# A change to a kernel

A Trainium2 kernel in raw Bass. Each change is traced through the code before it is run; then its result is given, and at the end why.

## The inputs

From the reference program:

~~~python
kernel_name = 'mk_seq_postln_d1_jaxref_r4_309a5f'
~~~

The reference program's inputs, by name, type and shape:

~~~text
L0_attn_x: float32 [8, 512, 256]
L0_attn_in_proj_w: float32 [512, 256]
L0_attn_in_proj_b: float32 [512]
L0_attn_conv_w: float32 [256, 1, 4]
L0_attn_conv_b: float32 [256]
L0_attn_bc_w: float32 [32, 256]
L0_attn_bc_b: float32 [32]
L0_attn_dt_w: float32 [256, 256]
L0_attn_dt_b: float32 [256]
L0_attn_A_log: float32 [256, 16]
L0_attn_D: float32 [256]
L0_attn_out_w: float32 [256, 256]
L0_attn_out_b: float32 [256]
L0_attn_ln_g: float32 [256]
L0_attn_ln_b: float32 [256]
L0_ffn_router_weight: float32 [8, 256]
L0_ffn_router_bias: float32 [8]
L0_ffn_gate_up_proj: float32 [8, 1024, 256]
L0_ffn_gate_up_proj_bias: float32 [8, 1024]
L0_ffn_down_proj: float32 [8, 256, 512]
L0_ffn_down_proj_bias: float32 [8, 256]
~~~

## The kernel

This version passes the check below. Parts that the changes do not touch are left out, as marked.

~~~python
from contextlib import ExitStack
import numpy as np
import concourse.bass as bass
from concourse import mybir
F32 = mybir.dt.float32
F32R = mybir.dt.float32r
BF16 = mybir.dt.bfloat16
U32 = mybir.dt.uint32
I32 = mybir.dt.int32
ALU = mybir.AluOpType
ACT = mybir.ActivationFunctionType
AX = mybir.AxisListType
P = 128
SEQS, LEN, D = 8, 512, 256
TOKENS = SEQS * LEN
STATE, TAPS = 16, 4
HALVES = D // P
CHPG = P // STATE
GROUPS = D // CHPG
SLOTS = STATE
TT = LEN // P
EPS = 1e-5
E, TOPK, INNER = 8, 4, 512
ALPHA, LIMIT = 1.702, 7.0
TOP = ALPHA * LIMIT / (1.0 + float(np.exp(-ALPHA * LIMIT)))
TILE = 512
SUBS = TILE // P
ROW = 272
COL_TOKEN, COL_WEIGHT = D, D + 1
QUEUE = TOKENS + TILE
CH = INNER // P
KD = D // P
W_GU, W_D, W_B = KD * 2 * INNER, CH * D, 2 * CH + D
W_ALL = W_GU + W_D + W_B
class Seq:
    def __init__(self, half, off):
        self.off, self.half = off, half
        self.n = 2 * half + off
        self.p = off % 2
        self.use = half + off // 2
    def at(self, d):
        return Seq(self.half, self.off + d)
class Round:
# ... lines 44 to 52 left out
        self.last = like == Round.LAST
# ... lines 54 to 58 left out
    def block(self, name):
        start = sum(len(Round(Seq(0, i), i).blocks()) for i in range(Round.FIRST, self.like))
        k = start + self.blocks().index(name)
        return k % 2, k // 2 + 1
ROUNDS = [Round(Seq(0, i), i) for i in range(Round.FIRST, Round.LAST + 1)]
def constants():
    p = np.arange(P)
    col = np.arange(P)
    c = {}
    c["pick"] = (p[:, None] < STATE) & (col[None, :] == CHPG * p[:, None] + CHPG - 1)
    c["b_or_c"] = p[:, None] // STATE == np.arange(2)[None, :]
    c["ident"] = p[:, None] == col[None, :]
    c["before"] = p[:, None] < col[None, :]
    c["ones"] = np.ones((P, P))
    e = np.arange(E)
    c["lower"] = np.broadcast_to(e[None, :] < e[:, None], (P, E, E))
# ... lines 75 to 81 stand in the diff
EARLY, EARLY_SEQS = 6, 5
assert EARLY_SEQS * LEN * TOPK - E * (TILE - 1) > (EARLY - 1) * TILE
TILES = TOKENS * TOPK // TILE + E
PLANNED = TILES + 2
CONSTANTS = constants()
class Steps:
# ... lines 88 to 93 left out
    def step(self, ins):
        self.k += 1
        k = self.k
        ins.then_inc(self.sem, 1)
        yield
        self.eng.wait_ge(self.sem, self.base + k)
# ... lines 100 to 102 left out
        for c in list(chains):
            if next(c, "end") == "end":
                chains.remove(c)
NW = 2 * D + D + D + 2 * STATE
# ... lines 107 to 113 stand in the diff
def build(nc, ctx, ins, out):
    def sem(name):
        return ctx.enter_context(nc.semaphore(name))
    def sb(name, *shape, dt=F32, at=ctx):
        return at.enter_context(nc.sbuf_tensor(name, [P, *shape], dt))
    def part(tensor, at, *shape):
        n = int(np.prod(shape))
        letters = "abc"[:len(shape)]
        text = f"p ({' '.join(letters)}) -> p {' '.join(letters)}"
        return tensor[:, at:at + n].rearrange(text, **dict(zip(letters, shape)))
    def ps(name, cols, at=ctx):
        return at.enter_context(nc.psum_tensor(name, [P, cols], F32))
    queues = nc.dram_tensor("queues", [E * QUEUE + TILE, ROW], F32).ap()
    total = nc.dram_tensor("total", [TOKENS + TILE, D], F32).ap()
    bc_rows = nc.dram_tensor("bc_rows", [2, STATE, 2, LEN], F32).ap()
# ... lines 129 to 133 left out
    small = sb("small", sum(int(np.prod(shape)) for _, *shape in SMALL))
    at, small_parts = 0, {}
    for name, *shape in SMALL:
        small_parts[name] = part(small, at, *shape)
        at += int(np.prod(shape))
    (ident, raw_rate, b_bc, b_or_c, b_in, b_conv, b_dt, skip, tap, wr, lower, upper, slot, c_queue, c_spill, token,
     ln_g, ln_b, b_router) = small_parts.values()
    FIRST_COLS = sum(int(np.prod(shape)) for _, *shape in FIRST_SMALL)
    scrap = sb("scrap", 3)
    neg_half = sb("neg_half", TT)
    expert_i = sb("expert_i", PLANNED, dt=I32)
    row_i = sb("row_i", PLANNED, dt=I32)
    base_i = sb("base_i", E, dt=I32)
    pairs_i = sb("pairs_i", 1, dt=I32)
# ... lines 148 to 150 left out
    first_rows = sb("first_rows", SUBS, ROW)
    rows = [sb(f"rows{i}", TT, ROW) for i in range(2)]
    pad = sb("pad", SUBS, ROW)
    expo = sb("expo", HALVES, LEN)
    rest = sb("rest", HALVES, LEN)
# ... lines 156 to 158 left out
    top = sb("top", TT)
    ex = sb("ex", TT, E)
    den = sb("den", 2, TT)
    place = sb("place", TT, E)
    spot = sb("spot", TT, TOPK, E)
    spot_sum = sb("spot_sum", TT, TOPK)
    index = [sb(f"index{i}", TT * TOPK, dt=U32) for i in range(2)]
    used_i = sb("used_i", E, dt=I32)
    first_tok = [sb(f"first_tok{i}", SUBS, dt=U32) for i in range(2)]
    tok = [sb(f"tok{i}", SUBS, dt=U32) for i in range(2)]
    share = [sb(f"share{i}", SUBS) for i in range(2)]
    one = ctx.enter_context(ExitStack())
    IN, DT_, OUT, BC = 0, 2 * D, 3 * D, 4 * D
    taps = sb("taps", HALVES * TAPS, P, at=one)
    set_up = sb("set_up", 2 * P + D, at=one)
    c_before, ones_f, b_out = set_up[:, 0:P], set_up[:, P:2 * P], set_up[:, 2 * P:2 * P + D]
    reorder = sb("reorder", P, at=one)
    table = sb("table", 1, at=one)
    rate_t = sb("rate_t", HALVES, P, at=one)
    rate = sb("scan_rate", HALVES, STATE, at=one)
    skip_w = sb("skip_w", HALVES, P, at=one)
    A = KD * LEN
    xt = part(first_raw, 0, KD, LEN)
    xpad = part(first_raw, 2 * A, HALVES, TAPS - 1 + LEN)
    relu = part(first_raw, A, HALVES, LEN)
    xc = [sb(f"xc{i}", HALVES, LEN, at=one) for i in range(2)]
    sg = [sb(f"sg{i}", HALVES, LEN, at=one) for i in range(2)]
    RING, AHEAD = 4, 6
    SKEW = 14
    bc = [part(tile, SKEW, 2, 2, LEN).bitcast(F32) for tile in (first_wh, first_wl)]
    bc += [part(sb(f"bc{i}", 4 * LEN + 16, at=one), SKEW, 2, 2, LEN) for i in range(2, RING)]
    bc_out = sb("bc_out", LEN, at=one)
    b_bc2 = sb("b_bc2", 1, at=one)
    b_rest = sb("b_rest", D, at=one)
    b_part = sb("b_part", D, dt=BF16, at=one)
    dt = [sb(f"dt{i}", HALVES, LEN, at=one) for i in range(2)]
    decay = [sb(f"decay{i}", 2, LEN, at=one) for i in range(AHEAD)]
    state = [sb(f"state{i}", 2, LEN, at=one) for i in range(4)]
    read = sb("read", 4, 2, LEN, at=one)
    w = sb("w", KD, NW, at=one)
    before = sb("before", P, dt=BF16, at=one)
# ... lines 200 to 206 stand in the diff
    squares = sb("squares", TT, D, dt=BF16, at=one)
    neg_mean = sb("neg_mean", 2, TT, at=one)
    neg_16th = sb("neg_16th", 2, TT, at=one)
    norm_c = sb("norm_c", 3, TT, at=one)
    rstd = sb("rstd", 2, TT, at=one)
    x1t = sb("x1t", KD, LEN, at=one)
    logp = x1t
    cmp = sb("cmp", TT, E, E, at=one)
    last_stats = sb("last_stats", TT, 6, at=one)
    last_mv = sb("last_mv", 2, TT, 2, at=one)
    last_neg = sb("last_neg", 2, TT, at=one)
    pone = ctx.enter_context(ExitStack())
    p_bank = [ps(f"p_bank{i}", 512, at=pone) for i in range(2)]
    p_u = ps("p_u", HALVES * LEN, at=pone)
    p_bu = ps("p_bu", 2 * LEN, at=pone)
    p_y = [ps(f"p_y{i}", LEN, at=pone) for i in range(2)]
# ... lines 223 to 235 left out
    s_normed1, s_scaled, s_x1 = (sem(n) for n in ("s_normed1", "s_scaled", "s_x1"))
    s_offset, s_t, s_less = sem("s_offset"), sem("s_t"), sem("s_less")
    s_route, s_rexp, s_chosen, s_index = (sem(n) for n in ("s_route", "s_rexp", "s_chosen", "s_index"))
    s_last_stats, s_last_mv, s_last_eps, s_last_rstd, s_last_z = (
        sem(n) for n in ("s_last_stats", "s_last_mv", "s_last_eps", "s_last_rstd", "s_last_z"))
    s_table = sem("s_table")
    s_scrap = sem("s_scrap")
    s_left = sem("s_left")
# ... lines 244 to 250 stand in the diff
    first_loads.append((small[:, 0:FIRST_COLS], ins["small"][:, 0:FIRST_COLS]))
    loads = [(w[:, k, DT_:NW], ins["weights"][k, :, DT_:NW]) for k in range(KD)]
    loads += [(reorder[:, :], ins["pick"]), (small[:, FIRST_COLS:], ins["small"][:, FIRST_COLS:]),
              (set_up[:, :], ins["set_up"])]
    FIRST_SETUP, SETUP = 16 * len(first_loads), 16 * len(loads)
    def after(eng, s, n):
        if not isinstance(n, int) or n > 0:
# ... lines 258 to 264 left out
    def of_state(t, which):
        return row_of(t, which).unsqueeze(1).broadcast_to([P, HALVES, LEN])
    def halves_done(s, t):
        return HALVES * (SLOTS * s.n + t + 1)
    def flat(ap):
        return ap.rearrange("p a b -> p (a b)")
    def full(eng, r, name):
        bank, n = r.block(name)
        eng.wait_ge(bank_full[bank], n)
        return p_bank[bank], bank_read[bank]
    c_tile, past = part(flat(expo[:, :, :]), 0, PLANNED, E), part(flat(expo[:, :, :]), PLANNED * E, 2, PLANNED, E)
# ... lines 276 to 280 left out
    one.close()
# ... lines 282 to 323 left out
    def make_padding(dve):
        dve.memset(pad[:, :, :], 0.0).then_inc(s_ends, 1)
        dve.wait_ge(s_ends, 1)
        dve.tensor_copy(pad[:, :, COL_TOKEN].bitcast(I32), c_spill[:, :]).then_inc(s_ends, 1)
# ... lines 328 to 376 left out
    def copy_weights(act, t, part):
# ... lines 378 to 382 left out
        at = slice(part * GU // 2, (part + 1) * GU // 2) if part < 2 else slice(GU, NWE)
        act.activation(wh[t.p][:, at], raw_w[t.p][:, at], ACT.Copy).then_inc(s_wh, 1)
    def rest_of_weights(dve, t, part):
        dve.wait_ge(s_wh, 3 * t.n + 1 + part)
# ... lines 387 to 390 left out
        at = slice(part * GU // 2, (part + 1) * GU // 2) if part < 2 else slice(GU, NWE)
        last = dve.tensor_tensor(wl[t.p][:, at], raw_w[t.p][:, at], wh[t.p][:, at].bitcast(F32), ALU.subtract)
        if part > 0:
            last.then_inc(s_wl, 1)
    def transpose_tile(pe, t):
        pe.wait_ge(s_rows[t.p], 16 * (t.use + 1))
        after(pe, s_xl, KD * t.n)
        for k in range(KD):
            for a in range(SUBS):
                mm = pe.transpose(p_x[k][:, a * P:(a + 1) * P], xq[t.p][:, a, k * P:(k + 1) * P], ident[:, :])
            mm.then_inc(s_tr, 1)
    AHEAD_OF_LOOP = CH
    def up_projection(pe, t, i):
# ... lines 404 to 408 left out
        for to, at in ((p_g[i % 2], i * P), (p_up[i % 2], INNER + i * P)):
            for k in range(KD):
                c = k * 2 * INNER + at
                for m, (w, v) in enumerate(((wh, xh), (wh, xl), (wl, xh))):
                    mm = pe.matmul(to[:, :], w[t.p][:, c:c + P], v[t.p][:, k, :],
                                   start=(k == 0 and m == 0), stop=(k == KD - 1 and m == 2))
        mm.then_inc(s_gu, 1)
# ... lines 416 to 434 left out
    def copy_product(act, t, i):
# ... lines 436 to 438 left out
        act.activation(ah[:, i, :], a_v[i % 2][:, :], ACT.Copy).then_inc(s_ah, 1)
    def copy_tile(act, t, k):
# ... lines 441 to 443 left out
        act.activation(xh[t.p][:, k, :], p_x[k][:, :], ACT.Copy).then_inc(s_xh, 1)
# ... lines 445 to 452 left out
    def copy_tokens(dve, t):
# ... lines 454 to 456 left out
        dve.tensor_copy(tokens_of(t)[:, :], xq[t.p][:, :, COL_TOKEN].bitcast(I32)).then_inc(s_tok, 1)
    def copy_share(act, t, expert):
        act.wait_ge(s_rows[t.p], 16 * (t.use + 1))
        act.activation(share[t.p][:, :], xq[t.p][:, :, bass.ds(expert + COL_WEIGHT, 1)].rearrange("p a b -> p (a b)"),
                       ACT.Copy).then_inc(s_share, 1)
# ... lines 462 to 479 left out
    def write_spare_rows(sp):
        sp.dma_start(queues[E * QUEUE:, :].rearrange("(p a) c -> p a c", a=SUBS), pad[:, :, :]).then_inc(s_pad, 16)
        sp.dma_start(total[TOKENS:, :].rearrange("(p a) d -> p a d", a=SUBS), pad[:, :, 0:D]).then_inc(s_spare, 16)
    def write_ends(sp, some):
        for e in some:
            row = sp.value_load(base_i[0:1, e:e + 1], min_val=e * QUEUE, max_val=e * QUEUE + TOKENS)
            sp.dma_start(queues[bass.ds(row, TILE), :].rearrange("(p a) c -> p a c", a=SUBS), pad[:, :, :]).then_inc(s_pad, 16)
    def pe_stage1(pe):
# ... lines 488 to 491 left out
        def order_rate():
            pe.wait_ge(s_const, SETUP)
            for h in range(HALVES):
                mm = pe.transpose(p_y[h][0:STATE, 0:P], raw_rate[:, STATE * h:STATE * (h + 1)], ident[:, :])
            mm.then_inc(s_order, 1)
        def place_rate():
            pe.wait_ge(s_set_act, 1)
            for h in range(HALVES):
                for a in reversed(range(CHPG)):
                    shift = CHPG - 1 - a
                    mm = pe.matmul(p_u[0:P - shift, STATE * h:STATE * (h + 1)], reorder[0:STATE, shift:P],
                                   rate_t[0:STATE, h, STATE * a:STATE * (a + 1)], start=(a == CHPG - 1), stop=(a == 0),
                                   skip_group_check=True)
            mm.then_inc(s_order, 1)
# ... lines 506 to 509 left out
        def product(out, weight, rhs, stop=True):
            for k in range(KD):
                mm = pe.matmul(out, weight(k), rhs(k), start=(k == 0), stop=(k == KD - 1 and stop))
# ... lines 513 to 520 left out
        def convolve(r, h, some):
# ... lines 522 to 528 left out
            for j in some:
                mm = pe.matmul(p_bank[b][:, :], taps[:, TAPS * h + j, :], xpad[:, h, j:j + LEN],
                               start=(j == 0), stop=(j == TAPS - 1))
            if TAPS - 1 in some:
                mm.then_inc(bank_full[b], 1)
# ... lines 534 to 538 left out
        def sum_states(s, t):
            n = SLOTS * s.n + t
            if t == 0:
                after(pe, s_y, s.n)
                for h in range(HALVES):
                    pe.matmul(p_y[h][:, :], skip_w[:, h, :], xc[s.p][:, h, :], start=True, stop=False)
            pe.wait_ge(s_read, n + 1)
            for h in range(HALVES):
                mm = pe.matmul(p_y[h][:, :], ident[:, :], read[:, t % 4, h, :], start=False, stop=(t == SLOTS - 1))
            mm.then_inc(s_added, 1)
        def project_out(r, b):
# ... lines 550 to 553 left out
            for i in range(2):
# ... lines 555 to 560 left out
                mm = pe.matmul(to, ident[:, :], x[:, 2 * b + i, :], start=False, stop=True)
            mm.then_inc(done, 1)
        def transpose_rows(r, k):
            bank, done = block(r, f"tr{k}")
# ... lines 565 to 571 stand in the diff
            for k in range(KD):
                src, n = r.block(f"tr{k}")
                pe.wait_ge(bank_read[src], n)
            for t in range(TT):
                for k in range(KD):
                    mm = pe.matmul(bank[:, t * E:(t + 1) * E], x1t[:, k, t * P:(t + 1) * P], wr[:, k, :],
                                   start=(k == 0), stop=(k == KD - 1))
            mm.then_inc(done, 1)
        def count(r):
            bank, done = block(r, "cnt")
            pe.wait_ge(s_chosen, r.s.at(-2).n + 1)
            pe.matmul(bank[:, 0:(TT + 1) * E], before[:, :], flat(chosen[:, :, :]), start=True, stop=False,
                      skip_group_check=True)
            for t in range(TT):
                n = TT - t
                mm = pe.matmul(bank[:, (t + 1) * E:(TT + 1) * E], ones[:, :],
                               chosen[:, t:t + 1, :].broadcast_to([P, n, E]), start=False, stop=(t == TT - 1),
                               skip_group_check=True)
            mm.then_inc(done, 1)
        for r in ROUNDS:
            for t in range(SLOTS):
# ... lines 593 to 623 left out
                if r.a and t in (5, 6):
                    half = TAPS // 2 * (t - 5)
# ... lines 626 to 640 left out
    def act_stage1(act):
# ... lines 642 to 652 left out
        def rate_exp():
            act.wait_ge(s_order, 2)
            act.activation(flat(rate[:, :, :]), p_u[:, 0:GROUPS], ACT.Exp).then_inc(s_set_act, 1)
# ... lines 656 to 668 left out
        def silu(r):
# ... lines 670 to 673 left out
            if r.like == Round.FIRST:
                act.activation(table[:, :], table[:, :], ACT.Copy).then_inc(s_silu, 1)
            else:
                act.activation(flat(xc[s.p][:, :, :]), flat(xc[s.p][:, :, :]), ACT.Silu).then_inc(s_silu, 1)
        def silu_gate(r):
# ... lines 679 to 682 left out
            act.activation(flat(sg[s.p][:, :, :]), flat(sg[s.p][:, :, :]), ACT.Silu).then_inc(s_sg, 1)
# ... lines 684 to 689 left out
        def softplus_exp(r):
# ... lines 691 to 693 left out
            act.activation(flat(expo[:, :, :]), flat(expo[:, :, :]), ACT.Exp, scale=-1.0).then_inc(s_exp, 1)
            store_bc(r)
            act.wait_ge(s_exp, s.n + 1)
            act.activation(flat(rest[:, :, :]), flat(expo[:, :, :]), ACT.Identity, bias=1.0).then_inc(s_t, 1)
            if r.like > Round.FIRST:
                act.wait_ge(s_t, s.n + 1)
                act.activation(flat(rest[:, :, :]), flat(rest[:, :, :]), ACT.Identity, bias=1.0, scale=-1.0).then_inc(s_less, 1)
        def softplus_log(r):
            if r.d:
                full(act, r, "rt")
            act.activation(flat(logp[:, :, :]), flat(expo[:, :, :]), ACT.Ln, bias=1.0).then_inc(s_log, 1)
# ... lines 705 to 713 left out
        def decays(s, t):
# ... lines 715 to 717 left out
            for h in range(HALVES):
                act.activation(decay[(SLOTS * s.n + t) % AHEAD][:, h, 1:LEN], dt[s.p][:, h, 1:LEN], ACT.Exp, scale=rate[:, h, t:t + 1])\
                   .then_inc(s_decay, 1)
        def load_x(r):
            s = r.s
            after(act, s_residual, s.n)
            act.dma_start(x[:, :, :], ins["x"][bass.ds(s.n, 1), :, :].rearrange("s (t p) d -> (s p) t d", p=P))\
               .then_inc(s_x, 16)
        def start_total(r):
# ... lines 727 to 733 stand in the diff
                t = 2 * b + i
                last = act.activation(z[:, t, :], bank[:, i * D:(i + 1) * D], ACT.Copy, accum_out=row_sum[:, 0, t:t + 1])
            last.then_inc(done, 1)
        def variance(r, which):
# ... lines 738 to 744 left out
            act.activation(neg_16th[:, which, :], row_sum[:, which, :], ACT.Copy, scale=-1.0 / (16 * D))
            act.activation(neg_mean[:, which, :], row_sum[:, which, :], ACT.Copy, scale=-1.0 / D).then_inc(s_mean, 1)
# ... lines 747 to 751 left out
        def apply_norm(s, which, to, done):
            act.wait_ge(s_rstd, 2 * s.n + which + 1)
            for t in range(TT):
                last = act.activation(to[:, t, 0:D], z[:, t, :], ACT.Identity, bias=neg_mean[:, which, t:t + 1],
                                      scale=rstd[:, which, t:t + 1])
            last.then_inc(done, 1)
# ... lines 758 to 764 stand in the diff
            act.activation(x1t[:, k, :], bank[:, :], ACT.Copy).then_inc(done, 1)
        def router_exp(r):
            s = r.s.at(-2)
            act.wait_ge(s_rexp, 2 * s.n + 1)
            act.activation(flat(ex[:, :, :]), flat(ex[:, :, :]), ACT.Exp).then_inc(s_rexp, 1)
        DECAYS = {0: (2,), 1: (3,), 2: (4, 5), 3: (6,), 4: (7, 8), 5: (9, 10), 6: (11,), 9: (12,), 10: (13,),
                  12: (14,), 13: (15,)}
        for r in ROUNDS:
            for t in range(SLOTS):
# ... lines 774 to 789 left out
                if r.a and t == 7:
                    store_conv(r, 1)
                    silu(r)
                    if r.b:
                        silu_gate(ROUNDS[ROUNDS.index(r) - 1])
# ... lines 795 to 798 left out
                if r.b and not r.a and t == 7:
                    silu_gate(ROUNDS[ROUNDS.index(r) - 1])
# ... lines 801 to 858 left out
    def dve_setup(dve):
# ... lines 860 to 862 left out
        for i in range(HALVES * TAPS):
            dve.tensor_scalar(taps[:, i, :], ident[:, :], tap[:, i // TAPS, i % TAPS:i % TAPS + 1], None, ALU.mult)
# ... lines 865 to 867 left out
        steps = Steps(dve, s_raw, 0, 10)
        steps.then(dve.tensor_tensor(b_bc[:, :], b_bc[:, :], b_or_c[:, :], ALU.mult))
        dve.tensor_reduce(b_bc2[:, :], b_bc[:, :], AX.X, ALU.add).then_inc(s_set_dve, 1)
        dve.wait_ge(s_const, SETUP)
        steps.then(dve.tensor_tensor(b_rest[:, :], b_out[:, :], ln_b[:, :], ALU.subtract))
        steps.then(dve.memset(b_parts[:, :], 0.0))
        for i in range(3):
# ... lines 875 to 877 left out
            steps.then(dve.scalar_tensor_tensor(b_parts[:, :], b_part[:, :], ident[:, i:i + 1], b_parts[:, :],
                                                ALU.mult, ALU.add))
    def dve_setup_rest(dve):
# ... lines 881 to 885 left out
        dve.tensor_copy(before[:, :], c_before)
        dve.tensor_copy(ones[:, :], ones_f)
        dve.memset(scrap[:, 2:3], 0.0).then_inc(s_left, 1)
# ... lines 889 to 894 stand in the diff
        for i in range(AHEAD):
            last = dve.memset(decay[i][:, :, 0:1], 0.0)
        last.then_inc(s_set_dve, 1)
# ... lines 898 to 900 left out
    def dve_stage1(dve):
        dve_setup(dve)
        def softplus_rest(r):
            s = r.s.at(1)
            dve.wait_ge(s_t, s.n + 1)
            dve.scalar_tensor_tensor(flat(rest[:, :, :]), flat(rest[:, :, :]), -1.0, flat(expo[:, :, :]),
                                     ALU.add, ALU.subtract).then_inc(s_rest, 1)
        def add_log(r):
            s = r.s.at(1)
            dve.wait_ge(s_log, s.n + 1)
            dve.tensor_tensor(flat(relu[:, :, :]), flat(relu[:, :, :]), flat(logp[:, :, :]), ALU.add).then_inc(s_sum, 1)
        def scan_inputs(r):
# ... lines 913 to 915 left out
            dve.tensor_tensor(flat(dt[s.p][:, :, :]), flat(relu[:, :, :]), flat(rest[:, :, :]),
                              ALU.subtract if r.like == Round.FIRST else ALU.add).then_inc(s_dt, 1)
        def drive(r):
# ... lines 919 to 922 left out
            dve.tensor_tensor(p_u[:, :], flat(dt[s.p][:, :, :]), flat(xc[s.p][:, :, :]), ALU.mult).then_inc(s_u, 1)
# ... lines 924 to 931 left out
        def scan(s, t, h):
# ... lines 933 to 936 left out
            dve.tensor_tensor_scan(state[t % 4][:, h, :], decay[(SLOTS * s.n + t) % AHEAD][:, h, :], p_bu[:, h * LEN:(h + 1) * LEN],
                                   0.0, ALU.mult, ALU.add).then_inc(s_state, 1)
# ... lines 939 to 945 left out
        def residual(r):
            s = r.s.at(-1)
            dve.wait_ge(s_scaled, s.n + 1)
            for t in range(TT):
                last = dve.scalar_tensor_tensor(z[:, t, :], z[:, t, :], 1.0, x[:, t, :], ALU.mult, ALU.add,
                                                accum_out=row_sum[:, 1, t:t + 1])
            last.then_inc(s_residual, 1)
        def last_moments(which, source):
# ... lines 954 to 961 left out
            dve.tensor_scalar(last_mv[:, which, :, 1], last_mv[:, which, :, 1], EPS, None, ALU.add)
            dve.tensor_scalar(last_neg[:, which, :], last_mv[:, which, :, 0], -1.0, None, ALU.mult).then_inc(s_last_eps, 1)
            dve.wait_ge(s_last_eps, which + 1)
        def last_norm1(r):
# ... lines 966 to 969 left out
            for t in range(TT):
                last = dve.scalar_tensor_tensor(z[:, t, :], projected(t), last_neg[:, 0, t:t + 1], ln_g[:, :],
                                                ALU.add, ALU.mult)
# ... lines 973 to 978 left out
            for t in range(TT):
                last = dve.scalar_tensor_tensor(z[:, t, :], z[:, t, :], rstd[:, 0, t:t + 1], x[:, t, :], ALU.mult, ALU.add)
            last.then_inc(s_last_z, 1)
        def last_norm2(r):
# ... lines 983 to 992 stand in the diff
            s = r.s.at(-2)
            bank, done = full(dve, r, "rt")
            dve.tensor_tensor(lg[:, :, :], bank[:, 0:TT * E].rearrange("p (t e) -> p t e", e=E),
                              b_router[:, :].unsqueeze(1).broadcast_to([P, TT, E]), ALU.add).then_inc(done, 1)
# ... lines 997 to 1000 left out
            yield from steps.step(dve.tensor_tensor(cmp[:, :, :, :], other, own, ALU.subtract))
            dve.tensor_reduce(top[:, :], lg[:, :, :], AX.X, ALU.max)
            yield from steps.step(dve.tensor_tensor(cmp[:, :, :, :], cmp[:, :, :, :],
                                                    lower[:, :, :].unsqueeze(1).broadcast_to([P, TT, E, E]), ALU.is_gt))
            yield from steps.step(dve.tensor_reduce(rank[:, :, :], cmp[:, :, :, :], AX.X, ALU.add))
            dve.tensor_scalar(chosen[:, 0:TT, :], rank[:, :, :], float(TOPK), None, ALU.is_lt).then_inc(s_chosen, 1)
            dve.tensor_tensor(ex[:, :, :], lg[:, :, :], top[:, :].unsqueeze(2).broadcast_to([P, TT, E]), ALU.subtract)\
               .then_inc(s_rexp, 1)
        def weigh_experts(r, steps):
            s = r.s.at(-2)
            dve.wait_ge(s_rexp, 2 * s.n + 2)
            dve.wait_ge(s_chosen, s.n + 1)
# ... lines 1013 to 1022 stand in the diff
                                         base[:, :].unsqueeze(1).broadcast_to([P, TT, E]), ALU.add))
            dve.tensor_tensor(base[:, :], base[:, :], bank[:, TT * E:(TT + 1) * E], ALU.add).then_inc(done, 1)
        def places(r, steps):
            s = r.s.at(-2)
            yield from steps.step(dve.tensor_tensor(spot[:, :, :, :], rank[:, :, :].unsqueeze(2).broadcast_to([P, TT, TOPK, E]),
                                         slot[:, :, :].unsqueeze(1).broadcast_to([P, TT, TOPK, E]), ALU.is_equal))
            yield from steps.step(dve.tensor_tensor(spot[:, :, :, :], spot[:, :, :, :],
                                         place[:, :, :].unsqueeze(2).broadcast_to([P, TT, TOPK, E]), ALU.mult))
            yield from steps.step(dve.tensor_reduce(spot_sum[:, :, :], spot[:, :, :, :], AX.X, ALU.add))
# ... lines 1032 to 1034 left out
        for r in ROUNDS:
            for t in range(SLOTS):
# ... lines 1037 to 1039 left out
                if r.b:
                    for h in range(HALVES):
# ... lines 1042 to 1047 left out
                if r.d and t == 2:
                    route_steps = Steps(dve, s_route, r.s.at(-2).n, ROUTE_STEPS)
# ... lines 1050 to 1073 left out
                    for i in (2, 3):
                        clip_up(dve, early, i)
                        product_of_chunk(dve, early, i)
                    rest_of_product(dve, early, 2)
                if r.d and t == 6:
                    weave(weigh_experts(r, route_steps), places(r, route_steps))
                    assert route_steps.k == ROUTE_STEPS
                    dve.tensor_copy(index[r.s.at(-2).p][:, :], flat(spot_sum[:, :, :])).then_inc(s_index, 1)
                if r.like == Round.FIRST and t == 10:
                    softplus_rest(r)
                    add_log(r)
                if r.a and r.b and t == 13:
                    add_log(r)
                if r.a and t == 13:
                    scan_inputs(r)
# ... lines 1089 to 1094 left out
                if r.b:
                    for h in range(HALVES):
                        scan(r.s, t, h)
        return plan_steps
    def pool_stage1(pool):
# ... lines 1100 to 1105 left out
        def softplus_rest(r):
            s = r.s.at(1)
            pool.wait_ge(s_less, s.n)
            pool.tensor_tensor(rest[:, :, :], rest[:, :, :], expo[:, :, :], ALU.add).then_inc(s_rest, 1)
        def power(s, which):
            pool.wait_ge(s_var, 2 * s.n + which + 1)
            pool.tensor_tensor(rstd[:, which, :], var[:, which, :], norm_c[:, 2, :], ALU.add).then_inc(s_eps, 1)
            pool.wait_ge(s_eps, 2 * s.n + which + 1)
            pool.tensor_tensor(rstd[:, which, :], rstd[:, which, :], neg_half[:, :], ALU.pow).then_inc(s_pow, 1)
            pool.wait_ge(s_pow, 2 * s.n + which + 1)
            pool.tensor_tensor(neg_mean[:, which, :], neg_mean[:, which, :], rstd[:, which, :], ALU.mult)\
                .then_inc(s_rstd, 1)
        def last_power(which):
            pool.wait_ge(s_last_eps, which + 1)
            pool.tensor_tensor(rstd[:, which, :], last_mv[:, which, :, 1], neg_half[:, :], ALU.pow).then_inc(s_last_rstd, 1)
        def scale(r):
            s = r.s.at(-1)
            pool.wait_ge(s_normed1, s.n + 1)
            pool.tensor_tensor(z[:, :, :], z[:, :, :], ln_g[:, :].unsqueeze(1).broadcast_to([P, TT, D]), ALU.mult)\
                .then_inc(s_scaled, 1)
        def add_offset(r):
            s = r.s.at(-1)
            pool.wait_ge(s_x, 16 * (s.n + 1))
            pool.tensor_tensor(x[:, :, :], x[:, :, :], ln_b[:, :].unsqueeze(1).broadcast_to([P, TT, D]), ALU.add)\
                .then_inc(s_offset, 1)
        def scatter(s, some):
            if 0 in some:
                pool.wait_ge(s_index, s.n + 1)
                after(pool, s_scrap, s.n)
# ... lines 1135 to 1145 stand in the diff
            pool.wait_ge(s_bu, halves_done(r.s, t))
            if r.d and t == 2:
                pool.wait_ge(s_rexp, 2 * r.s.at(-2).n + 1)
            if r.like == SEQS - 1 and t == 2:
# ... lines 1150 to 1158 stand in the diff
        def release_rows(r):
            s = r.s.at(-3)
            pool.wait_ge(s_scat[s.p], 16 * TT * TOPK * (s.use + 1))
            pool.wait_ge(s_total[s.p], 16 * (s.use + 1))
            pool.wait_ge(s_left, s.n + 1)
            pool.tensor_tensor(scrap[:, 2:3], neg_half[:, 0:1], neg_half[:, 0:1], ALU.mult).then_inc(s_left, 1)
        for r in ROUNDS:
            for t in range(SLOTS):
                scatters = NEXT_TO_LAST if r.like == SEQS - 1 else SCATTERS
                if r.d and r.b and t in scatters:
                    scatter(r.s.at(-2), scatters[t])
                if r.like == SEQS and t in LAST_SCATTERS:
# ... lines 1171 to 1176 stand in the diff
                    read_state(r.s.at(-1), SLOTS - 1)
                if t > 0 and r.b:
# ... lines 1179 to 1189 stand in the diff
                if r.like == SEQS and t == 0:
                    scatter(r.s.at(-3), range(7, 14))
                    last_power(0)
                    scatter(r.s.at(-3), range(14, TT * TOPK))
                    last_power(1)
                if r.c and r.b and t == 6:
# ... lines 1196 to 1203 stand in the diff
            scatter(ROUNDS[-1].s.at(-2), range(TT * TOPK // 2, TT * TOPK))
        return scatter_rest
    def sp_stage1(sp):
        def load_sequence(r):
# ... lines 1208 to 1211 left out
            sp.dma_start(xt[:, :, :], ins["x_t"][bass.ds(s.n, 1), :, :].rearrange("s (k p) l -> (s p) k l", p=P))\
# ... lines 1213 to 1219 left out
        def replicate(s, pair):
# ... lines 1221 to 1224 left out
            sp.dma_start(bc[pair % RING][:, :, :, :], rows_of.unsqueeze(0).broadcast_to([P, 2, 2, LEN]))\
# ... lines 1226 to 1257 left out
    def pe_stage2(pe):
        ends = []
        def down_projection(t, i):
# ... lines 1261 to 1271 left out
            for a in range(SUBS):
                to = p_o[a // 2][:, (a % 2) * D:(a % 2 + 1) * D]
                for m, (v, w) in enumerate(((ah, wh), (ah, wl), (al, wh))):
                    mm = pe.matmul(to, v[:, i, a * P:(a + 1) * P], w[t.p][:, c:c + D],
                                   start=(i == 0 and a % 2 == 0 and m == 0), stop=(i == CH - 1 and m == 2),
                                   skip_group_check=True)
            mm.then_inc(s_down, 1)
# ... lines 1279 to 1291 left out
    def act_stage2(act):
        ends = []
        def weigh_output(t):
            act.wait_ge(s_share, t.n + 1)
            for a in range(SUBS):
                if a % 2 == 0:
                    act.wait_ge(s_o, 2 * t.n + a // 2 + 1)
                last = act.activation(output_of(t)[:, a, :], output_of(t)[:, a, :], ACT.Copy, scale=share[t.p][:, a:a + 1])
            last.then_inc(s_scaled_o, 1)
        for t in tiles(act, ends):
            later = has_earlier(t)
            if later:
                expert = act.value_load(expert_i[0:1, bass.ds(t.n, 1)], min_val=0, max_val=E - 1)
            for i in range(CH):
                if later:
                    copy_product(act, t.at(-1) if i == 0 else t, (i - 1) % CH)
                if later or i >= AHEAD_OF_LOOP:
                    read_gate(act, t, i)
                    read_up(act, t, i)
                if i == 0 and later:
                    copy_share(act, t, expert)
                if i == 0 and later:
                    copy_weights(act, t.at(1), 0)
                if i == 1 and later:
# ... lines 1316 to 1322 stand in the diff
        end = Seq(ends[0], 1)
        copy_product(act, end, CH - 1)
        weigh_output(end)
    def dve_stage2(dve, plan_steps):
        ends = []
        plan = plan_rest(dve, plan_steps)
        def read_output(t):
            for b in range(2):
                if b == 0:
                    dve.wait_ge(s_down, CH * (t.n + 1))
                dve.scalar_tensor_tensor(output_of(t)[:, 2 * b:2 * b + 2, :], p_o[b][:, :].rearrange("p (a d) -> p a d", d=D),
                                         1.0 / ALPHA, b_down[t.p][:, :].unsqueeze(1).broadcast_to([P, 2, D]),
                                         ALU.mult, ALU.add).then_inc(s_o, 1)
        for t in tiles(dve, ends):
            later = has_earlier(t)
            for i in range(CH):
                if later:
                    clip_up(dve, t, i)
                    product_of_chunk(dve, t, i)
                if isinstance(t.half, int):
                    for _ in range(4):
                        next(plan, None)
                if i == 0 and later:
                    rest_of_weights(dve, t, 2)
                if i == 1 and later:
                    read_output(t.at(-1))
                if i == 1 and later:
                    for k in range(KD):
                        rest_of_tile(dve, t.at(1), k)
                if i == 2 and later:
                    copy_tokens(dve, t)
                if i == 2 and later:
# ... lines 1355 to 1362 left out
    def pool_stage2(pool, scatter_rest):
        ends = []
        def add_output(t):
# ... lines 1366 to 1372 left out
            for a in range(SUBS):
                pool.indirect_dma_start(total, bass.IndirectOffsetOnAxis(ap=tokens_of(t)[:, a:a + 1], axis=0),
                                        output_of(t)[:, a, :], None, compute_op=ALU.add).then_inc(s_add[t.p], 16)
        pool.wait_ge(s_scrap, SEQS)
        pool.wait_ge(s_spare, 16)
        for i in range(2):
            pool.wait_ge(s_total[i], 16 * (SEQS // 2))
        for t in tiles(pool, ends):
            if has_earlier(t):
                add_output(t.at(-1))
            if isinstance(t.half, int) and t.n == 1:
                scatter_rest()
        add_output(Seq(ends[0], 1))
    def sp_stage2(sp):
# ... lines 1387 to 1390 left out
        def scattered(seqs):
            for i in range(2):
                sp.wait_ge(s_scat[i], 16 * TT * TOPK * ((seqs + 1 - i) // 2))
        bank, n = ROUNDS[SEQS - 1].block("in3")
# ... lines 1395 to 1403 left out
        for t in tiles(sp, ends):
            if isinstance(t.half, int) and t.n == EARLY - 1:
                sp.wait_ge(s_tables, 2)
                load_weights(sp, t.at(1))
                scattered(SEQS)
                sp.wait_ge(s_pad, 16 * (E + 1))
# ... lines 1410 to 1416 stand in the diff
    stage2_ends = []
    with nc.Block() as block:
        @block.tensor
# ... lines 1420 to 1490 left out
def kernel(**inputs):
# ... lines 1492 to 1497 left out
    def rows(v):
        return np.ascontiguousarray(np.broadcast_to(v, (P, v.size)))
    small = {
# ... lines 1501 to 1507 left out
        "b_bc": np.ascontiguousarray(np.tile(i["bc_b"].reshape(2, STATE), (1, CHPG)).T),
# ... lines 1509 to 1528 left out
    ins = {k: nc.dram_tensor(f"in_{k}", a.shape, mybir.dt.from_np(a.dtype), kind="ExternalInput").ap()
# ... lines 1530 to 1534 left out
~~~

## The check

Each version is built for the chip and then run in the instruction-level simulator with its race detector on. The run must end, and the outputs must be finite and agree with the reference within bounds. A version can fail by a data race, a semaphore race, a deadlock, NaN or inf, wrong values, a read of memory that it has not written, or a refusal by the build. The simulator fills memory that was never written with NaN and refuses most reads of bytes that still belong to an earlier tile. The race detector takes semaphore waits and drains, with what follows from them, as order. Queue order serves between TensorE's matmuls and transposes, except in the row-tile case below; on another engine it does not order a compute instruction's write after an earlier compute instruction's read, whatever the distance. It also counts as data races, when nothing orders them, two engines on one PSUM bank and 32-partition quadrant, reads included; two matmuls from different row tiles of one tiling mode into one bank and quadrant; and two Pool instructions in which different Q7 cores both read or both write the same 16 partitions, the cores being counted from each operand's start partition. A wait on an engine's compute instruction covers its earlier compute instructions. Most reads of SBUF or PSUM bytes last written under another tensor's name are refused, padding included.

## Change 1, to the kernel above

~~~diff
--- before.py
+++ after.py
@@ -75,7 +75,7 @@
     c["upper"] = np.broadcast_to(e[None, :] > e[:, None], (P, E, E))
     c["slot"] = np.broadcast_to(np.arange(TOPK)[:, None], (P, TOPK, E))
     c["queue"] = np.broadcast_to(e * QUEUE, (P, E))
-    c["token"] = p[:, None] + P * np.arange(TT)[None, :]
+    c["token"] = p[:, None] + P * np.arange(SEQS * TT)[None, :]
     c["spill"] = TOKENS + SUBS * p[:, None] + np.arange(SUBS)[None, :]
     c["tile"] = np.broadcast_to(np.arange(PLANNED)[:, None], (P, PLANNED, E))
     return {k: np.ascontiguousarray(np.broadcast_to(v, v.shape), dtype=np.float32).reshape(P, -1) for k, v in c.items()}
@@ -107,7 +107,7 @@
 FIRST_SMALL = (("ident", P), ("rate", GROUPS), ("b_bc", 2), ("b_or_c", 2), ("b_in", 4), ("b_conv", HALVES),
                ("b_dt", HALVES), ("skip", HALVES), ("taps", HALVES, TAPS))
 SMALL = FIRST_SMALL + (("wr", KD, E), ("lower", E, E), ("upper", E, E), ("slot", TOPK, E), ("queue", E),
-                       ("spill", SUBS), ("token", TT), ("ln_g", D), ("ln_b", D), ("b_router", E))
+                       ("spill", SUBS), ("token", SEQS * TT), ("ln_g", D), ("ln_b", D), ("b_router", E))
 def program(nc, ins, out):
     with ExitStack() as ctx:
         build(nc, ctx, ins, out)
@@ -200,7 +200,11 @@
     ones = sb("ones", P, dt=BF16, at=one)
     b_parts = sb("b_parts", D, dt=BF16, at=one)
     x = sb("x", TT, D, at=one)
-    y = sb("y", HALVES, LEN, at=one)
+    y_or_rows = sb("y", TT * ROW, at=one)
+    y = part(y_or_rows, 0, HALVES, LEN)
+    last_rows = part(y_or_rows, 0, TT, ROW)
+    def rows_of_seq(s):
+        return last_rows if s.n == SEQS - 1 else rows[s.p]
     z = sb("z", TT, D, at=one)
     row_sum = sb("row_sum", 2, TT, at=one)
     var = sb("var", 2, TT, at=one)
@@ -244,7 +248,7 @@
     s_scat = [sem(f"s_scat{i}") for i in range(2)]
     s_total = [sem(f"s_total{i}") for i in range(2)]
     s_residual = sem("s_residual")
-    ROUTE_STEPS = 12
+    ROUTE_STEPS = 10
     SMALLEST = 2.0 ** -126
     WARM = 12
     first_loads = [(w[:, k, 0:DT_], ins["weights"][k, :, 0:DT_]) for k in range(KD)]
@@ -565,7 +569,7 @@
             s = r.s.at(-2)
             pe.wait_ge(s_x1, s.n + 1)
             for t in range(TT):
-                mm = pe.transpose(bank[:, t * P:(t + 1) * P], rows[s.p][:, t, k * P:(k + 1) * P], ident[:, :])
+                mm = pe.transpose(bank[:, t * P:(t + 1) * P], rows_of_seq(s)[:, t, k * P:(k + 1) * P], ident[:, :])
             mm.then_inc(done, 1)
         def route(r):
             bank, done = block(r, "rt")
@@ -727,7 +731,7 @@
             s = r.s.at(-1)
             act.wait_ge(s_x1, s.n + 1)
             act.dma_start(total_rows[bass.ds(s.n, 1), :, :, :].rearrange("s p t d -> (s p) t d"),
-                          rows[s.p][:, :, 0:D]).then_inc(s_total[s.p], 16)
+                          rows_of_seq(s)[:, :, 0:D]).then_inc(s_total[s.p], 16)
         def take_out(r, b):
             bank, done = full(act, r, f"o{b}")
             for i in range(2):
@@ -758,7 +762,8 @@
         def second_norm(r):
             s = r.s.at(-1)
             after(act, s_left, s.n)
-            apply_norm(s, 1, rows[s.p], s_x1)
+            act.activation(rows_of_seq(s)[:, :, COL_TOKEN].bitcast(I32), token[:, TT * s.n:TT * (s.n + 1)], ACT.Copy)
+            apply_norm(s, 1, rows_of_seq(s), s_x1)
         def store_x1t(r, k):
             bank, done = full(act, r, f"tr{k}")
             act.wait_ge(s_sum, SEQS if not r.a else r.s.n + 1)
@@ -889,6 +894,7 @@
         dve.memset(chosen[:, :, :], 0.0)
         for h in range(HALVES):
             dve.tensor_scalar(skip_w[:, h, :], ident[:, :], skip[:, h:h + 1], None, ALU.mult)
+        dve.memset(y_or_rows[:, HALVES * LEN:], 0.0)
         for h in range(2):
             last = dve.memset(rows[h][:, :, :], 0.0)
         last.then_inc(s_set_dve, 1)
@@ -983,10 +989,10 @@
             s = r.s.at(-1)
             dve.wait_ge(s_last_z, 1)
             last_moments(1, lambda t: z[:, t, :])
-            dve.wait_ge(s_left, s.n)
+            dve.tensor_copy(rows_of_seq(s)[:, :, COL_TOKEN].bitcast(I32), token[:, TT * s.n:TT * (s.n + 1)])
             dve.wait_ge(s_last_rstd, 2)
             for t in range(TT):
-                last = dve.tensor_scalar(rows[s.p][:, t, 0:D], z[:, t, :], last_neg[:, 1, t:t + 1], rstd[:, 1, t:t + 1],
+                last = dve.tensor_scalar(rows_of_seq(s)[:, t, 0:D], z[:, t, :], last_neg[:, 1, t:t + 1], rstd[:, 1, t:t + 1],
                                          ALU.add, ALU.mult)
             last.then_inc(s_x1, 1)
         def rank_experts(r, steps):
@@ -1013,10 +1019,8 @@
             yield from steps.step(dve.tensor_tensor(ex[:, :, :], ex[:, :, :], chosen[:, 0:TT, :], ALU.mult))
             yield from steps.step(dve.tensor_reduce(den[:, 0, :], ex[:, :, :], AX.X, ALU.add))
             yield from steps.step(dve.reciprocal(den[:, 1, :], den[:, 0, :]))
-            dve.tensor_tensor(rows[s.p][:, :, COL_WEIGHT:COL_WEIGHT + E], ex[:, :, :],
+            dve.tensor_tensor(rows_of_seq(s)[:, :, COL_WEIGHT:COL_WEIGHT + E], ex[:, :, :],
                               den[:, 1, :].unsqueeze(2).broadcast_to([P, TT, E]), ALU.mult)
-            yield from steps.step(dve.tensor_copy(rows[s.p][:, :, COL_TOKEN].bitcast(I32), token[:, :]))
-            yield from steps.step(dve.tensor_scalar(token[:, :], token[:, :], float(LEN), None, ALU.add))
         def take_counts(r, steps):
             bank, done = full(dve, r, "cnt")
             steps.then(dve.tensor_tensor(place[:, :, :], bank[:, 0:TT * E].rearrange("p (t e) -> p t e", e=E),
@@ -1135,11 +1139,10 @@
                 pool.tensor_tensor(scrap[:, 1:2], neg_half[:, 0:1], neg_half[:, 0:1], ALU.mult).then_inc(s_scrap, 1)
             for i in some:
                 pool.indirect_dma_start(queues, bass.IndirectOffsetOnAxis(ap=index[s.p][:, i:i + 1], axis=0),
-                                        rows[s.p][:, i // TOPK, :], None).then_inc(s_scat[s.p], 16)
-        BEHIND_READ = (0,)
-        SCATTERS = {9: (1, 2), 10: (3,), 13: (4,)}
-        BEHIND_DRIVE = (5, 6)
-        NEXT_TO_LAST = {9: (1, 2), 10: (3,), 11: (4, 5), 12: (6,)}
+                                        rows_of_seq(s)[:, i // TOPK, :], None).then_inc(s_scat[s.p], 16)
+        SCATTERS = {8: (0, 1, 2), 10: (3,), 12: (4, 5)}
+        BEHIND_DRIVE = (6,)
+        NEXT_TO_LAST = {8: (0, 1, 2), 10: (3,), 11: (4, 5), 12: (6,)}
         LAST_SCATTERS = {13: range(TT * TOPK)}
         LATE_SCATTERS = {2: (7, 8, 9), 3: (10,), 4: (11, 12), 5: (13,), 6: (14, 15)}
         def while_scanning(r, t):
@@ -1150,9 +1153,9 @@
                 pool.wait_ge(s_tables, 1)
             if r.d and t == 6:
                 pool.wait_ge(s_index, r.s.at(-2).n + 1)
-            if r.c and t == 9:
+            if r.c and t == 8:
                 pool.wait_ge(s_residual, r.s.at(-1).n + 1)
-            if r.a and t == 13:
+            if r.a and t == 12:
                 pool.wait_ge(s_dt, r.s.at(1).n + 1)
             if r.a and t == 15:
                 pool.wait_ge(s_u, r.s.at(1).n + 1)
@@ -1171,6 +1174,8 @@
                     scatter(r.s.at(-2), LAST_SCATTERS[t])
                 if r.e and r.b and t in LATE_SCATTERS:
                     scatter(r.s.at(-3), LATE_SCATTERS[t])
+                if r.c and r.b and t == 12:
+                    power(r.s.at(-1), 1)
                 if r.b:
                     while_scanning(r, t)
                 if t == 0 and r.c:
@@ -1179,11 +1184,9 @@
                     read_state(r.s, t - 1)
                 if r.a and r.b and t == 10:
                     softplus_rest(r)
-                if r.d and r.b and t == 8:
-                    scatter(r.s.at(-2), BEHIND_READ)
                 if r.d and r.a and t == SLOTS - 1:
                     scatter(r.s.at(-2), BEHIND_DRIVE)
-                if r.e and not r.last and t == 9:
+                if r.e and r.b and t == 9:
                     release_rows(r)
                 if r.c and t == 0:
                     add_offset(r)
@@ -1196,8 +1199,6 @@
                     power(r.s.at(-1), 0)
                 if r.c and r.b and t == 7:
                     scale(r)
-                if r.c and r.b and t == 12:
-                    power(r.s.at(-1), 1)
             if r.last:
                 scatter(r.s.at(-2), range(TT * TOPK // 2))
         def scatter_rest():
@@ -1316,7 +1317,6 @@
                     for k in range(KD):
                         copy_tile(act, t.at(1), k)
                     copy_weights(act, t.at(1), 1)
-                if i == 2 and later:
                     weigh_output(t.at(-1))
                 if i == 3:
                     copy_weights(act, t.at(1), 2)
@@ -1410,7 +1410,7 @@
                 load_rows(sp, t.at(1))
             elif has_earlier(t):
                 load(t.at(1))
-            if isinstance(t.half, int) and t.n == 3:
+            if isinstance(t.half, int) and t.n == 4:
                 sp.wait_ge(s_ends, 3)
                 write_ends(sp, range(E))
         return ends[0]
~~~

### Trace

1. The diff, in order.
 - `c["token"]` and `SMALL`: `token` grows from 4 to 32 columns.
 - `y` becomes a view of `y_or_rows` [P, 1088]. `last_rows` views the same bytes, and `rows_of_seq` picks it for sequence 7.
 - `ROUTE_STEPS` goes 12 to 10.
 - The transposes, `start_total`, weights and scatter read or write through `rows_of_seq`.
 - `second_norm` gains an ACT token copy, and setup gains a DVE memset of columns 1024 to 1087.
 - `last_norm2` gains a token copy and loses `dve.wait_ge(s_left, s.n)`.
 - `weigh_experts` loses two steps.
 - The scatter tables, two Pool waits, `power(…, 1)` and `release_rows` move.
 - `weigh_output` goes to `i == 1`, and `write_ends` to `t.n == 4`.

2. Token values. Sequence s, subtile t reads column 4s+t, which holds p + 128(4s+t) = 512s + 128t + p. For s=0 that starts at 0, for s=3 at 1536, and for s=7, t=3 it reaches 4095. The old code added 512 after each sequence, so the values agree. Float to int32 is exact at this size. The source is SBUF and `.bitcast(I32)` is on a 4-byte element, which ACT and DVE may both write. The host rows come from `constants()`; its concatenation is not printed.

3. Step count. Printed steps are three in ranking (subtract, is_gt, reduce), three in weighing (mult, reduce, reciprocal), one in `take_counts` and three in `places`. The sum is 10, so the assert holds. The weight product now carries no increment. Does the scatter still see it? `s_index` is raised by a later DVE instruction, and a wait on it covers earlier ones. The next write of `ex` follows a later self-wait on `s_route` in the next ranking. Closed.

4. ACT token write. Quoted: `after(act, s_left, s.n)`, then the copy, then `apply_norm`, which waits `s_rstd`. The copy precedes that last wait.
 - For s=0 no `s_left` wait exists; is the DVE memset of `rows[0]` ordered? By then ACT has computed the second variance from `z`, which DVE's `residual` wrote with `s_residual` well after setup.
 - For s=2, `s_left >= 2` means sequence 0 was released: its 256 scatter counts and `s_total` have arrived.
 - Readers: the scatter waits `s_index`, which follows DVE's read of "rt", PE's `s_x1` wait and ACT's last norm instruction, which covers the copy.

5. Release count. The memset gives `s_left` = 1. With `r.e and r.b`, rounds 3 to 7 release sequences 0 to 4, ending at 6. `second_norm` for sequence 6 in round 7 needs 6, which the t=9 release in the same round supplies. Sequence 7 no longer waits for 7, so the missing sixth release starves no printed wait.

6. Scatter totals. An ordinary sequence issues 0,1,2 at t=8, 3 at t=10, 4,5 at t=12, 6 at t=15, then 7 to 15 in the next round by t=6: 16 in all, before the release at t=9. Sequence 5 issues 0 to 6 by `NEXT_TO_LAST`, then 7 to 15 at round 8, t=0. Sequence 6 issues all at t=13, and sequence 7 issues two halves. Every chunk appears once.

7. `last_rows` bytes. Row t starts at 272t; tokens lie at 256, 528, 800 and 1072. Padding of rows 0 to 2 holds finite `y` values under the same tensor name; row 3's columns 256 to 271 are 1072 to 1087, inside the memset. Can DVE overwrite `y` while PE still reads it? `last_norm1` normalises `projected(t)`, so the output matmuls, the last readers of `y`, are finished before `s_last_z`.

8. Lifetime. `y_or_rows` belongs to `one`, which is closed, while `scatter_rest` reads sequence 7's second half during stage 2 at `t.n == 1`. Does a stage-2 tensor lie on it? `taps` to `w` sum to roughly 29,800 words before `x` and `y`, so `y` starts near word 31,000. The printed weight and tile sizes suggest stage-2 buffers of about 25,000 words, but their allocation lines are left out. No printed line shows an overlap. Growth is 368 bytes, and the full total cannot be formed.

9. The removed wait and `index`. The old `s_left >= 7` in DVE also followed sequence 5's scatters. DVE later writes `index[1]` for sequence 7 in round 9, the same buffer those scatters took offsets from. What orders this now? Pool issues chunks 7 to 13, `last_power(0)`, chunks 14 and 15, then `last_power(1)`. DVE waits `s_last_rstd` 2, so it follows the issue of every one of those DMAs on Pool. It does not follow their completion. The Trainium skill's DMA page states that on the Pool path the Q7 cores write the descriptors in software; offsets consumed there are covered by the Pool order. If the offsets count as read until the DMA completes, a race remains. No printed line decides which.

10. Pool moves against deadlock. At t=12 Pool waits `s_dt`, raised by DVE in slot 13, with reads done through 10. DVE up to there scans slot 12, which reuses `state[0]` and needs read 8. `power(…, 1)` now comes before that wait, so ACT's second norm is not held by it. At t=8 the `s_residual` wait follows `scale` at t=7, and the reads through 6 suffice for DVE. No cycle.

11. Stage 2. `weigh_output(t-1)` at i=1 waits `s_o`, from DVE's `read_output` at i=1. That DVE slot needs chunk 1's gate and up reads, issued earlier by ACT, and `s_down`, whose chunk-3 product ACT copied at i=0. PE's loop order is left out. `write_ends` at tile 4 still precedes the `s_pad` wait at tile 5.

12. Weighing. Counts, values and bytes agree, and no certain fault appears. The riskiest access is the rewrite of `index[1]`, closed by `s_last_rstd` for offsets read on Pool; if offsets belong to the DMA, a data race would be met. The overlay of step 8 ranks second. The forecast leans to a pass.

Verdict before the run: it passes the check (chance of passing: 60 in 100).

### Result

The version failed with a data race.

~~~text
RaceCondition: Single-core race (core 0)
WRITE(index1) without proper synchronization with prior op READ(index1) that updates s_scat1 to 528, but this WRITE only waited on s_scat1 >= 512.
Prior Instruction I-7430 :  PL DMACopy out=[dt.float32@queues_set:[[272, 37376], [1, 272]]] in=[dt.float32@rows1_set:[[1088, 128], [1, 272]], dt.uint32@index1_set:[[16, 128], [1, 1]], R[Pool_last_index_7428]] queue=qPoolDynamic mode=Copy oob_is_err=True cce_op=AluOpType.bypass single_packet=False ant_dge_precooked=False  update:S[s_scat1]+=16
Current Instruction I-6052 : DVE TensorCopy wait:S[s_route]>=80 out=[dt.uint32@index1_set:[[16, 128], [1, 16]]] in=[dt.float32@spot_sum_set:[[16, 128], [1, 16]]]  update:S[s_index]++1
~~~

## Trying a fix

Step 9's open branch is the one met: the offsets count as read until completion. Sequence 5's first scatter takes `s_scat1` to 528, DVE follows only 512, and `s_route>=80` marks sequence 7's `index[1]` copy. That copy needs 768; waiting there leaves `last_norm2` unheld.

~~~diff
--- before.py
+++ after.py
@@ -1083,4 +1083,6 @@
                     weave(weigh_experts(r, route_steps), places(r, route_steps))
                     assert route_steps.k == ROUTE_STEPS
+                    if r.s.at(-2).n == SEQS - 1:
+                        dve.wait_ge(s_scat[r.s.at(-2).p], 16 * TT * TOPK * r.s.at(-2).use)
                     dve.tensor_copy(index[r.s.at(-2).p][:, :], flat(spot_sum[:, :, :])).then_inc(s_index, 1)
                 if r.like == Round.FIRST and t == 10:
~~~

For sequence 7, `use` is 3, so DVE waits 16 * 16 * 3 = 768, all of sequences 1, 3 and 5. Pool issues sequence 5's last chunks in round 8 before `last_power(1)`, so no cycle forms. Sequence 7's own scatters follow `s_index`, so none can fill the count early. Sequence 6 is still covered by `s_left` 6. The remaining risk is a hidden fault in stage 2, chiefly the closed `y_or_rows` bytes or the moved `weigh_output`. Chance of passing: 83 in 100.

The patched version passed the check.

The pass confirms that the 768 wait closes the reported race and that no other fault shows in the check, the overlay of step 8 included; the patched version was not run on a chip. It cures the fault with the order the rewrite needs. It gives up only DVE's freedom to write sequence 7's index, and to start the DVE work queued behind that write, before sequence 5's scatters complete. Restoring the round 8 release and the wait in `last_norm2` would also restore the missing order, but hold DVE earlier; that variant was not run.

## Why change 1 failed

The deciding rule comes from the message: for the race detector, an indirect DMA's offset read ends only at its own completion increment, not when a later Pool instruction runs.

Before the change, sequence 5's release waited for all its scatters, and `s_left` carried that order to DVE. `last_rows` replaced this protection for the rows, but the index buffer stayed shared.

Harm on a chip is unclear: the Trainium skill's DMA page has Q7 cores build these descriptors before data moves, and `last_power(1)` follows them on Pool, but the order in which offsets are read is not settled by what is printed here.

The trace in hindsight. Step 9 found the right pair and saw that the order "does not follow their completion", but then wrote "No printed line decides which". Step 12 called the write closed by `s_last_rstd` only for offsets read on Pool, kept the race as the other case, and leaned to a pass.

The assumption it leaned on was that a Pool instruction issued later ends the offset read of an earlier DMA. The scatter itself carries `.then_inc(s_scat[s.p], 16)`, and its offset operand is one of its reads. The skill's DMA page gives the completion semaphore as the ordering an author has.

Step 5 counted releases correctly, 1 + 5 = 6, but asked only whether a wait would starve, not what the dropped release protected besides `rows[1]`. Step 1 was loose in saying that `release_rows` moves: it stays at `t == 9`, and its condition now leaves out round 8.

The second suspicion, the overlay of step 8, rests on layout that the patch leaves alone. The patched version keeps that layout and passed the check.

To carry over. When a buffer is split so that a release wait can go, list every other buffer that the wait guarded, such as a scatter's offsets. Order each rewrite after the DMA's completion semaphore, not after later instructions on the issuing engine.
